# A change to a kernel

A Trainium2 kernel in raw Bass. Each change is traced through the code before it is run; then its result is given, and at the end why.

## The inputs

From the reference program:

~~~python
kernel_name = 'mk_gnn_preln_d4_gnn_r8_241e1e'
~~~

The reference program's inputs, by name, type and shape:

~~~text
x: float32 [12500, 32]
src: int32 [212500]
dst: int32 [212500]
edge_attr_3: float32 [212500, 3]
edge_weight: float32 [212500]
L0_gnn_W: float32 [64, 32]
L0_gnn_b: float32 [32]
L2_gnn_w1: float32 [1, 64]
L2_gnn_b1: float32 [64]
L2_gnn_w2: float32 [64, 384]
L2_gnn_b2: float32 [384]
L3_gnn_W: float32 [32, 32]
L3_gnn_bias: float32 [32]
~~~

## The kernel

This version passes the check below. Parts that the changes do not touch are left out, as marked.

~~~python
import concourse.bass as bass
from concourse import mybir
from contextlib import ExitStack
from math import pi, sqrt
fp32 = mybir.dt.float32
bf16 = mybir.dt.bfloat16
i32 = mybir.dt.int32
ALU = mybir.AluOpType
ACT = mybir.ActivationFunctionType
AX = mybir.AxisListType.X
P = 128
N, F = 12500, 32
E = 212500
J = -(-N // P)
NP = P * J
C = 32
ITERS = -(-E // (P * C * 2))
T = ITERS * 2 * C
# ... lines 19 to 31 stand in the diff
def gnn_program(nc, x, src, dst, attr, weight, w_sage, b_sage, w1, b1, w2, b2, w_gcn, b_gcn, out):
    ctx = ExitStack()
    def sb(name, shape, dt=fp32):
# ... lines 35 to 39 left out
    def dram(name, shape, dt=fp32):
        return nc.dram_tensor(name, shape, dt, kind="Internal").ap()
    with ctx:
        table = [dram(f"node_table{k}", (NP, F)) for k in range(4)]
        scans = {k: dram(f"edge_scans{k}", (EP + 1, F)) for k in (0, 2, 3)}
        spread = dram("edge_spread", (EP + NP, F))
        carried = {k: dram(f"carried{k}", (NP + P, F)) for k in (0, 2, 3)}
        cursor = dram("cursor", (NP + P, 1))
        records = dram("records", (EP, REC))
        part = [dram(f"source_sums{k}", (NP + P, FM)) for k in range(TABLES)]
        src_i = sb("src_i", [P, T + C], i32)
        wgt = sb("wgt", [P, T + C])
        dst_f = sb("dst_f", [P, T])
        same = sb("same", [P, T])
        rvec = sb("rvec", [P, T, 3])
        share_a = sb("share_a", [P, 2 * T])
        lo, hi = share_a[:, 0:T], share_a[:, T:2 * T]
        share_b = sb("share_b", [P, 3328])
        zeros = share_b[:, :]
        xs = sb("xs", [P, J, F])
        hn = sb("hn", [P, J, F])
        ag = sb("ag", [P, J, F])
        tmp = sb("tmp", [P, J * FM])
        tmpv = tmp[:, 0:J * F].rearrange("p (j f) -> p j f", f=F)
        got = sb("got", [P, 2, C, F])
        xT = sb("xT", [P, 2, F, W1])
        keep = sb("keep", [P, 2, F, W1])
        sc = sb("sc", [P, 2, F, W1])
        rows = sb("rows", [P, 2, C, F])
        dst_i = rows[:, :, :, :].rearrange("p h t f -> p (h t f)").bitcast(i32)[:, 0:T]
        idx = sb("idx", [P, 2, C], i32)
        idxf = sb("idxf", [P, 2, C])
# ... lines 72 to 77 stand in the diff
        widx_f = sb("widx_f", [P, C])
        VEC, PAIR = 6 * MUL, 2 * MUL
        red = share_a[:, 0:2 * C * VEC].rearrange("p (h t q) -> p h t q", h=2, q=VEC)
# ... lines 81 to 100 left out
        lower = sb("lower", [P, P])
# ... lines 102 to 108 left out
        dump = sb("dump", [P, 1])
        cnt = sb("cnt", [P, J])
        run = sb("run", [P, J])
# ... lines 112 to 117 left out
        last_i = sb("last_i", [P, J], i32)
        rcnt = sb("rcnt", [P, J])
        isd = sb("isd", [P, J])
        st1 = sb("st1", [P, J])
        st2 = sb("st2", [P, J])
        st3 = sb("st3", [P, J])
# ... lines 124 to 127 left out
        cidx = sb("cidx", [P, 1], i32)
        dst0_i = sb("dst0_i", [P, 1], i32)
# ... lines 130 to 133 left out
        node_i = sb("node_i", [P, 1], i32)
        place = sb("place", [P, 1])
# ... lines 136 to 140 left out
        carry = sb("carry", [P, F])
        head = sb("head", [P, F])
        stage = share_c[:, 0:NB * 2 * F].rearrange("p (j f) -> p j f", j=NB)
# ... lines 144 to 146 left out
        b_sage_s = sb("b_sage_s", [P, F])
        b_gcn_s = sb("b_gcn_s", [P, F])
        pbc = [pb(f"pbc{k}") for k in range(2)]
        pr = [pb(f"pr{k}") for k in range(4)]
        pm = [pb(f"pm{k}") for k in range(2)]
        hist = pr[0][:, 0:J]
        S = {}
        def s(name):
            if name not in S:
                S[name] = sem(name)
            return S[name]
        def past(value):
            return not isinstance(value, int) or value > 0
        def steps(eng, body):
# ... lines 161 to 170 stand in the diff
            def step(self, it):
                self.it, self.n = it, 0
            def do(self, ins, wait_now=True):
                self.n += 1
                ins.then_inc(s(self.name), 1)
                if wait_now:
                    self.now()
                return self.n
            def now(self, n=None):
                self.eng.wait_ge(s(self.name), self.it * self.per + (self.n if n is None else n) + self.before)
        def node_rows(t):
            return t.rearrange("(p j) f -> p (j f)", p=P)
        ZERO_RUNS = [(spread[0:EP, :].rearrange("(p t) f -> p (t f)", p=P), T * F)]
# ... lines 184 to 187 left out
        ZEROED = sum(-(-n // 3328) for _, n in ZERO_RUNS) + 3
        block = ctx.enter_context(nc.Block())
# ... lines 190 to 206 stand in the diff
            sp.dma_start(b_gcn_s[:, :], b_gcn.rearrange("(a f) -> a f", a=1).broadcast_to([P, F])).then_inc(s("weights_in"), 16)
# ... lines 208 to 221 left out
            def store_scans(k):
                view = scans[k][0:EP, :].rearrange("(p t) f -> p t f", t=T)
                def body(it):
                    for h in range(2):
                        sp.wait_ge(s(f"rows_ready_{h}"), OLD[k] + it + 1)
                        sp.dma_start(view[:, bass.ds(it * (2 * C) + h * C, C), :], rows[:, h, :, :]).then_inc(s(f"rows_stored_{h}"), 16)
                steps(sp, body)
            def load_carried(k):
# ... lines 230 to 237 stand in the diff
            store_table(1)
            sp.wait_ge(s("starts_sent"), 16 * J)
            sp.wait_ge(s("heads_in"), 16)
            sp.dma_start(spread[0:EP, :].rearrange("(p t) f -> p t f", t=T)[:, 0, :], head[:, :]).then_inc(s("heads_stored"), 16)
            sp.wait_ge(s("heads_stored"), 16)
# ... lines 243 to 267 stand in the diff
            pool.memset(upper[:, :], 1.0).then_inc(s("const0"), 1)
            pool.memset(lower[:, :], 1.0).then_inc(s("const0"), 1)
# ... lines 270 to 281 left out
            with pool.If(pool.value_load(unsorted[0:1, 0:1], min_val=0, max_val=1)):
                pool.wait_ge(s("sort_cursors_stored"), 16)
# ... lines 284 to 290 stand in the diff
                    pool.indirect_dma_start(cursor, bass.IndirectOffsetOnAxis(ap=target_i[:, :], axis=0), next_place[:, :], None).then_inc(s("sort_moved"), 16)
# ... lines 292 to 304 stand in the diff
                steps(pool, body)
            def gather_ends(k):
# ... lines 307 to 324 stand in the diff
                    for t in range(C):
# ... lines 326 to 341 left out
            for k in (2, 3):
                gather_edges(k)
# ... lines 344 to 359 stand in the diff
                nc.scalar.activation(idx[:, h, :], src_i[:, bass.ds(it * (2 * C) + h * C, C)], ACT.Copy).then_inc(s(f"idx_ready{k}_{h}"), 1)
                if k == 2:
                    if past((2 * it + h - 1) * (C // G)):
# ... lines 363 to 382 stand in the diff
                        set_keep(k, it, h)
                        turn_in(k, it, h, f"got{k}", 16 * C)
# ... lines 385 to 407 stand in the diff
                        act.wait_ge(s(f"srcf_used_{h}"), it)
                    nc.scalar.activation(idxf[:, h, :], src_i[:, bass.ds(it * (2 * C) + h * C, C)], ACT.Copy).then_inc(s(f"srcf_ready_{h}"), 1)
                    set_keep(1, it, h)
                    turn_in(1, it, h, "spread_in", 16)
                for h in range(2):
                    for q in range(TABLES):
                        if past((2 * it + h - 1) * (16 * C // TABLES)):
                            act.wait_ge(s(f"added_{q}"), (2 * it + h - 1) * (16 * C // TABLES))
                    for g in range(C // (2 * G)):
                        if past((2 * it + h) * (C // G) + 2 * g + 2):
                            act.wait_ge(s("eq_used"), (2 * it + h) * (C // G) + 2 * g + 2)
# ... lines 419 to 431 stand in the diff
                got_sums = pm[b % 2][:, 0:2 * G * PAIR].rearrange("p (t k u) -> p t k u", k=2, u=MUL)
# ... lines 433 to 435 left out
            def layer2(it):
                for h in range(2):
# ... lines 438 to 446 left out
                    for g in range(C // G):
# ... lines 448 to 463 left out
                        nc.scalar.activation(hid[0:HID, g % 2, :], pbc[g % 2][0:HID, :], ACT.Relu, bias=b1c[:, :], scale=w1c[:, :]).then_inc(s("hid_ready"), 1)
                    pair_sums(it, h, 2)
# ... lines 466 to 472 stand in the diff
        def _(pe):
# ... lines 474 to 493 left out
            def histogram(it):
                for h in range(2):
                    for g in range(C // G):
                        n = (2 * it + h) * (C // G) + g
                        pe.wait_ge(s("onehots"), n + 1)
                        for c in range(G):
                            first = h == 0 and g == 0 and c == 0 and isinstance(it, int)
                            ins = nc.tensor.matmul(hist, one_hi[:, g % 2, c, :], one_lo[:, g % 2, c, :], start=first, stop=True, skip_group_check=True)
# ... lines 502 to 505 left out
            nc.tensor.matmul(pm[1][:, 0:P], dst_f[:, 0:1].broadcast_to([P, P]), ident[:, :], start=True, stop=True).then_inc(s("firsts_ps"), 1)
            def carry_product(k):
# ... lines 508 to 514 stand in the diff
                            pe.wait_ge(s(f"finished{k}"), it)
                        for n in range(NB // 2):
                            bank, at = pr[2 * half + n // 4], n % 4
                            ins = nc.tensor.matmul(bank[0:width, at * P:(at + 1) * P], stage[:, half * (NB // 2) + n, 0:width], ident[:, :], start=True, stop=True)
                        ins.then_inc(s(f"turned_ps{k}"), 1)
                        pe.wait_ge(s(f"turned_sb{k}"), 4 * it + 2 * half + 2)
                        for n in range(NB // 2):
# ... lines 522 to 528 stand in the diff
                for h in range(2):
                    pe.wait_ge(s(f"srcf_ready_{h}"), it + 1)
# ... lines 531 to 603 left out
        def _(dve):
# ... lines 605 to 615 left out
            ch.do(V.memset(xT[:, :, :, :], 0.0), False)
# ... lines 617 to 645 stand in the diff
            ch.do(V.tensor_copy(dump[:, :], dump_i[:, :]), False)
# ... lines 647 to 668 left out
            before_sort = ch.n
# ... lines 670 to 678 stand in the diff
                    V.tensor_tensor(one_hi[:, 0, :, :], bc(hi[:, cols], [P, G, P], 2), bc(pif[:, :], [P, G, P], 1), ALU.is_equal)
                    V.tensor_tensor(one_lo[:, 0, :, :], bc(lo[:, cols], [P, G, J], 2), bc(ji[:, :], [P, G, J], 1), ALU.is_equal).then_inc(s("sort_onehots"), 1)
# ... lines 681 to 732 left out
            ch.do(V.tensor_tensor(same[:, 1:T], dst_f[:, 1:T], dst_f[:, 0:T - 1], ALU.is_equal))
# ... lines 734 to 748 stand in the diff
                for h in range(2):
                    for g in range(C // G):
                        n = (2 * it + h) * (C // G) + g
                        if past(n - 1):
                            dve.wait_ge(s("counted"), n - 1)
# ... lines 754 to 760 stand in the diff
            ch.do(V.tensor_copy(cnt[:, :], hist))
# ... lines 762 to 781 left out
            ch.do(V.tensor_scalar(cidx_f[:, :], cidx_f[:, :], 0.0, None, ALU.is_equal), False)
            ch.do(V.tensor_tensor(cidx_t[:, :], dst_f[:, 0:1], dump[:, :], ALU.subtract))
# ... lines 784 to 879 stand in the diff
            ch.do(V.tensor_tensor(rt, rvec[:, :, 1], rvec[:, :, 1], ALU.mult))
# ... lines 881 to 883 left out
            dve.sem_inc(s("norm2"), 1)
# ... lines 885 to 888 left out
            dve.sem_inc(s("degree"), 1)
# ... lines 890 to 908 left out
            ch.do(V.tensor_scalar(c_vec, pick(0), norm1 * y0 / sqrt(3), None, ALU.mult), False)
# ... lines 910 to 915 stand in the diff
            FINISH, HALF, FINISH_AT = 9, 3 + C + C // 2, 4
            c2.per = 2 * (HALF + FINISH)
            def finish_messages(it, h):
# ... lines 919 to 940 left out
# ... lines 941 to 956 stand in the diff
                c2.before = 0 if isinstance(it, int) else -FINISH
                for h in range(2):
# ... lines 959 to 969 left out
                    for t in range(C + 2):
# ... lines 971 to 989 left out
                        if t >= 3 and t % 2 == 1 or t == C + 1:
                            a = t - 3
# ... lines 992 to 1026 stand in the diff
    import concourse.bacc as bacc
# ... lines 1028 to 1039 left out
~~~

## The check

Each version is built for the chip and then run in the instruction-level simulator with its race detector on. The run must end, and the outputs must be finite and agree with the reference within bounds. A version can fail by a data race, a semaphore race, a deadlock, NaN or inf, wrong values, a read of memory that it has not written, or a refusal by the build. The simulator fills memory that was never written with NaN and refuses most reads of bytes that still belong to an earlier tile.

## Change 1, to the kernel above

~~~diff
--- before.py
+++ after.py
@@ -19,13 +19,14 @@
 EP = P * T
 W1 = C + 1
 FM = F + 1
-TABLES = 8
+TABLES = 4
 REC = 6
 PARTS = 4
 G = 4
 HID = 64
 MUL = 8
 NB = 14
+BLOCKS = J // NB
 TURN = {0: 1, 2: 2, 3: 3}
 OLD = {k: (TURN[k] - 1) * ITERS for k in TURN}
 EPS = 1e-5
@@ -72,6 +73,7 @@
         msg = share_a[:, 0:2 * C * FM].rearrange("p (h t f) -> p h t f", h=2, f=FM)
         sums = share_b[:, 0:2 * C * FM].rearrange("p (h t f) -> p h t f", h=2, f=FM)
         share_c = sb("share_c", [P, 15 * C * MUL])
+        part_in = [tmp, share_a, share_b, share_c]
         eq = share_c[:, 0:2 * G * P].rearrange("p (h q) -> p h q", h=2)
         earlier = share_c[:, 2 * G * P:3 * G * P]
         dup = sb("dup", [P, C])
@@ -161,10 +163,6 @@
             body(0)
             with eng.Fori(1, ITERS) as it:
                 body(it)
-        def body_steps(eng, body):
-            body(0)
-            with eng.Fori(1, J // NB) as it:
-                body(it)
         class Chain:
             def __init__(self, eng, name, per_step=0, before=0):
                 self.eng, self.name, self.per, self.n, self.before, self.it = eng, name, per_step, 0, before, 0
@@ -190,17 +188,19 @@
         @block.sync
         def _(sp):
             sp.wait_ge(s("pads_set"), 6)
-            full, rest = E // T, E % T
-            for name, tile, src_ap in (("dst_in", dst_i, dst), ("src_in", src_i, src), ("wgt_in", wgt, weight)):
-                sp.dma_start(tile[0:full, 0:T], src_ap[0:full * T].rearrange("(p t) -> p t", t=T)).then_inc(s(name), 16)
-                sp.dma_start(tile[full:full + 1, 0:rest], src_ap[full * T:E].rearrange("(p t) -> p t", p=1)).then_inc(s(name), 16)
-            rv = rvec[:, :, :].rearrange("p t c -> p (t c)")
-            sp.dma_start(rv[0:full, :], attr[0:full * T, :].rearrange("(p t) c -> p (t c)", t=T)).then_inc(s("attr_in"), 16)
-            sp.dma_start(rv[full:full + 1, 0:3 * rest], attr[full * T:E, :].rearrange("(p t) c -> p (t c)", p=1)).then_inc(s("attr_in"), 16)
+            def load_padded(name, tile, src_ap, width):
+                full, rest = src_ap.shape[0] // width, src_ap.shape[0] % width
+                most = full // 16 * 16
+                for a, b in ((0, most), (most, full)):
+                    sp.dma_start(tile[a:b, 0:width], src_ap[a * width:b * width].rearrange("(p t) -> p t", t=width)).then_inc(s(name), 16)
+                sp.dma_start(tile[full:full + 1, 0:rest], src_ap[full * width:].rearrange("(p t) -> p t", p=1)).then_inc(s(name), 16)
             nfull, nrest = N // J, N % J
             xv = xs[:, :, :].rearrange("p j f -> p (j f)")
-            sp.dma_start(xv[0:nfull, :], x[0:nfull * J, :].rearrange("(p j) f -> p (j f)", j=J)).then_inc(s("x_in"), 16)
-            sp.dma_start(xv[nfull:nfull + 1, 0:nrest * F], x[nfull * J:N, :].rearrange("(p j) f -> p (j f)", p=1)).then_inc(s("x_in"), 16)
+            load_padded("x_in", xv, x.rearrange("n f -> (n f)"), J * F)
+            load_padded("dst_in", dst_i, dst, T)
+            load_padded("src_in", src_i, src, T)
+            load_padded("wgt_in", wgt, weight, T)
+            load_padded("attr_in", rvec[:, :, :].rearrange("p t c -> p (t c)"), attr.rearrange("e c -> (e c)"), 3 * T)
             sp.dma_start(w_sage_s[:, :], w_sage).then_inc(s("weights_in"), 16)
             sp.dma_start(w_gcn_s[:, :], w_gcn.rearrange("o i -> i o"), allow_slow_non_contiguous=True).then_inc(s("weights_in"), 16)
             sp.dma_start(b_sage_s[:, :], b_sage.rearrange("(a f) -> a f", a=1).broadcast_to([P, F])).then_inc(s("weights_in"), 16)
@@ -230,8 +230,9 @@
                 sp.wait_ge(s("carry_sent"), 16 * TURN[k])
                 sp.dma_start(tmp[:, 0:J * F], node_rows(carried[k][0:NP, :])).then_inc(s("carried_in"), 16)
             def store_table(k):
-                sp.wait_ge(s("normed"), k + 1)
-                sp.dma_start(node_rows(table[k]), hn[:, :, :].rearrange("p j f -> p (j f)")).then_inc(s("table_stored"), 16)
+                for b in range(BLOCKS):
+                    sp.wait_ge(s("normed"), BLOCKS * k + b + 1)
+                    sp.dma_start(table[k].rearrange("(p j) f -> p j f", p=P)[:, b * NB:(b + 1) * NB, :], hn[:, b * NB:(b + 1) * NB, :]).then_inc(s("table_stored"), 16)
             store_table(0)
             store_scans(0)
             load_carried(0)
@@ -243,25 +244,26 @@
             view = spread[0:EP, :].rearrange("(p t) f -> p t f", t=T)
             def load_spread(it):
                 for h in range(2):
-                    if past(it):
-                        sp.wait_ge(s(f"turned_in1_{h}"), it)
+                    sp.wait_ge(s(f"turned_in_{h}"), ITERS + it)
                     sp.dma_start(got[:, h, :, :], view[:, bass.ds(it * (2 * C) + h * C, C), :]).then_inc(s(f"spread_in_{h}"), 16)
             steps(sp, load_spread)
             sp.wait_ge(s("adds_done"), 1)
             for k in range(TABLES):
-                if k >= 1:
-                    sp.wait_ge(s("part_added"), k)
-                sp.dma_start(tmp[:, 0:J * FM], node_rows(part[k][0:NP, :])).then_inc(s("part_in"), 16)
+                sp.dma_start(part_in[k][:, 0:J * FM], node_rows(part[k][0:NP, :])).then_inc(s(f"part_in{k}"), 16)
             store_table(2)
             store_scans(2)
             load_carried(2)
             store_table(3)
             store_scans(3)
             load_carried(3)
-            sp.wait_ge(s("x_done"), 1)
-            sp.dma_start(out[0:nfull * J, :].rearrange("(p j) f -> p (j f)", j=J), xv[0:nfull, :]).then_inc(s("out_stored"), 16)
-            sp.dma_start(out[nfull * J:N, :].rearrange("(p j) f -> p (j f)", p=1), xv[nfull:nfull + 1, 0:nrest * F]).then_inc(s("out_stored"), 16)
-            sp.wait_ge(s("out_stored"), 32)
+            for b in range(BLOCKS):
+                lo_c, hi_c = b * NB * F, (b + 1) * NB * F
+                sp.wait_ge(s("x_done"), b + 1)
+                sp.dma_start(out[0:nfull * J, :].rearrange("(p j) f -> p (j f)", j=J)[:, lo_c:hi_c], xv[0:nfull, lo_c:hi_c]).then_inc(s("out_stored"), 16)
+                if lo_c < nrest * F:
+                    top = min(hi_c, nrest * F)
+                    sp.dma_start(out[nfull * J:N, :].rearrange("(p j) f -> p (j f)", p=1)[:, lo_c:top], xv[nfull:nfull + 1, lo_c:top]).then_inc(s("out_stored"), 16)
+            sp.wait_ge(s("out_stored"), 16 * (BLOCKS + -(-nrest // NB)))
         @block.gpsimd
         def _(pool):
             pool.memset(ident[:, :], 0.0).then_inc(s("const0"), 1)
@@ -284,7 +286,7 @@
                 with pool.Fori(0, T) as t:
                     pool.wait_ge(s("sort_staged"), t + 1)
                     pool.sem_inc(s("pool_passed"), 1)
-                    pool.indirect_dma_start(place[:, :], None, cursor, bass.IndirectOffsetOnAxis(ap=node_i[:, :], axis=0)).then_inc(s("sort_cursor_in"), 16)
+                    pool.indirect_dma_start(place[:, :], None, cursor[0:NP, :], bass.IndirectOffsetOnAxis(ap=node_i[:, :], axis=0)).then_inc(s("sort_cursor_in"), 16)
                     pool.wait_ge(s("sort_placed"), t + 1)
                     pool.sem_inc(s("pool_passed"), 1)
                     pool.indirect_dma_start(records, bass.IndirectOffsetOnAxis(ap=place_i[:, :], axis=0), rec[:, :], None).then_inc(s("sort_moved"), 16)
@@ -292,13 +294,13 @@
                     pool.wait_ge(s("sort_moved"), 32 * (t + 1))
                     pool.sem_inc(s("pool_passed"), 1)
             def gather_edges(k):
-                pool.wait_ge(s("table_stored"), 16 * (k + 1))
+                pool.wait_ge(s("table_stored"), 16 * BLOCKS * (k + 1))
                 def body(it):
                     for h in range(2):
                         pool.wait_ge(s(f"idx_ready{k}_{h}"), it + 1)
                         pool.sem_inc(s("pool_passed"), 1)
-                        if past(it):
-                            pool.wait_ge(s(f"turned_in{k}_{h}"), it)
+                        if past(k * ITERS + it):
+                            pool.wait_ge(s(f"turned_in_{h}"), k * ITERS + it)
                         pool.sem_inc(s("pool_passed"), 1)
                         for t in range(C):
                             pool.indirect_dma_start(got[:, h, t, :], None, table[k], bass.IndirectOffsetOnAxis(ap=idx[:, h, t:t + 1], axis=0)).then_inc(s(f"got{k}_{h}"), 16)
@@ -307,18 +309,20 @@
                 for h in range(2):
                     pool.wait_ge(s(f"rows_stored_{h}"), 16 * (OLD[k] + ITERS))
                 pool.wait_ge(s("carry_ready"), TURN[k])
-                pool.indirect_dma_start(carried[k], bass.IndirectOffsetOnAxis(ap=cidx[:, :], axis=0), carry[:, :], None).then_inc(s("carry_sent"), 16)
                 if k == 0:
                     pool.wait_ge(s("places_ready"), 2)
                     pool.wait_ge(s("zeros_stored"), 16 * ZEROED)
+                pool.indirect_dma_start(carried[k], bass.IndirectOffsetOnAxis(ap=cidx[:, :], axis=0), carry[:, :], None).then_inc(s("carry_sent"), 16)
                 for j in range(J):
-                    pool.indirect_dma_start(ag[:, j, :], None, scans[k], bass.IndirectOffsetOnAxis(ap=last_i[:, j:j + 1], axis=0)).then_inc(s("ends_in"), 16)
-            pool.wait_ge(s("zeros_stored"), 16 * ZEROED)
+                    pool.indirect_dma_start(ag[:, j, :], None, scans[k], bass.IndirectOffsetOnAxis(ap=last_i[:, j:j + 1], axis=0)).then_inc(s(f"ends_in_{j // NB}"), 16)
             gather_edges(0)
             gather_ends(0)
-            pool.wait_ge(s("table_stored"), 16 * 2)
-            pool.indirect_dma_start(head[:, :], None, table[1], bass.IndirectOffsetOnAxis(ap=dst0_i[:, :], axis=0)).then_inc(s("heads_in"), 16)
             for j in range(J):
+                if j % NB == 0:
+                    pool.wait_ge(s("normed"), BLOCKS + j // NB + 1)
+                if j == J - NB:
+                    pool.wait_ge(s("table_stored"), 16 * BLOCKS * 2)
+                    pool.indirect_dma_start(head[:, :], None, table[1], bass.IndirectOffsetOnAxis(ap=dst0_i[:, :], axis=0)).then_inc(s("heads_in"), 16)
                 pool.indirect_dma_start(spread, bass.IndirectOffsetOnAxis(ap=first_i[:, j:j + 1], axis=0), hn[:, j, :], None).then_inc(s("starts_sent"), 16)
             def add_sums(it):
                 for h in range(2):
@@ -344,16 +348,18 @@
                 gather_ends(k)
         @block.scalar
         def _(act):
-            act.wait_ge(s("zeros_set"), 1)
-            for k in (0, 2, 3):
-                act.dma_start(scans[k][EP:EP + 1, :], zeros[0:1, 0:F]).then_inc(s("zeros_stored"), 16)
-            for view, n in ZERO_RUNS:
-                for a in range(0, n, 3328):
-                    b = min(n, a + 3328)
-                    act.dma_start(view[:, a:b], zeros[:, 0:b - a]).then_inc(s("zeros_stored"), 16)
-            def root(k):
-                act.wait_ge(s("var"), k + 1)
-                nc.scalar.activation(st3[:, :], st2[:, :], ACT.Sqrt).then_inc(s("std"), 1)
+            def store_zeros():
+                act.wait_ge(s("zeros_set"), 1)
+                for k in (0, 2, 3):
+                    act.dma_start(scans[k][EP:EP + 1, :], zeros[0:1, 0:F]).then_inc(s("zeros_stored"), 16)
+                for view, n in ZERO_RUNS:
+                    for a in range(0, n, 3328):
+                        b = min(n, a + 3328)
+                        act.dma_start(view[:, a:b], zeros[:, 0:b - a]).then_inc(s("zeros_stored"), 16)
+            def root(k, b):
+                js = slice(b * NB, (b + 1) * NB)
+                act.wait_ge(s("var"), BLOCKS * k + b + 1)
+                nc.scalar.activation(st3[:, js], st2[:, js], ACT.Sqrt).then_inc(s("std"), 1)
             def stage_idx(k, it, h):
                 if past(it * (16 * C)):
                     act.wait_ge(s(f"got{k}_{h}"), it * (16 * C))
@@ -363,20 +369,22 @@
                         act.wait_ge(s("w_spread"), (2 * it + h - 1) * (C // G))
                     nc.scalar.activation(idxf[:, h, :], wgt[:, bass.ds(it * (2 * C) + h * C, C)], ACT.Copy).then_inc(s(f"w_ready_{h}"), 1)
             def set_keep(k, it, h):
-                if past(it):
-                    act.wait_ge(s(f"scanned{k}_{h}"), it)
+                if past(k * ITERS + it):
+                    act.wait_ge(s(f"scanned_{h}"), k * ITERS + it)
                 nc.scalar.activation(keep[:, h, :, 1:W1], same[:, bass.ds(it * (2 * C) + h * C, C)].unsqueeze(1).broadcast_to([P, F, C]),
-                                     ACT.Copy).then_inc(s(f"keep_ready{k}_{h}"), 1)
+                                     ACT.Copy).then_inc(s(f"keep_ready_{h}"), 1)
             def turn_in(k, it, h, source, per):
                 act.wait_ge(s(f"{source}_{h}"), (it + 1) * per)
-                nc.scalar.activation(xT[:, h, :, 1:W1], got[:, h, :, :].rearrange("p t f -> p f t"), ACT.Copy).then_inc(s(f"turned_in{k}_{h}"), 1)
+                nc.scalar.activation(xT[:, h, :, 1:W1], got[:, h, :, :].rearrange("p t f -> p f t"), ACT.Copy).then_inc(s(f"turned_in_{h}"), 1)
             def turn_out(k, it, h):
-                act.wait_ge(s(f"scanned{k}_{h}"), it + 1)
+                act.wait_ge(s(f"scanned_{h}"), k * ITERS + it + 1)
                 if past(OLD[k] + it):
                     act.wait_ge(s(f"rows_stored_{h}"), (OLD[k] + it) * 16)
                 nc.scalar.activation(rows[:, h, :, :], sc[:, h, :, 1:W1].rearrange("p f t -> p t f"), ACT.Copy).then_inc(s(f"rows_ready_{h}"), 1)
             def sum_sources(k):
                 stage_idx(k, 0, 0)
+                if k == 0:
+                    store_zeros()
                 def body(it):
                     for h in range(2):
                         stage_idx(k, it + h, 1 - h)
@@ -385,23 +393,27 @@
                         turn_out(k, it, h)
                 steps(act, body)
             def dense(k, width):
-                def body(it):
+                for it in range(BLOCKS):
                     for half in range(2):
-                        a = half * (NB // 2)
                         act.wait_ge(s(f"turned_ps{k}"), 2 * it + half + 1)
                         if past(2 * it + half):
                             act.wait_ge(s(f"product{k}"), 2 * it + half)
                         for b in range(2):
                             m = (4, 3)[b]
                             nc.scalar.activation(turned[0:width, b * 4 * P:(b * 4 + m) * P], pr[2 * half + b][0:width, 0:m * P], ACT.Copy).then_inc(s(f"turned_sb{k}"), 1)
-                body_steps(act, body)
-            root(0)
-            act.wait_ge(s("src_in"), 32)
+                    if k == 0:
+                        root(1, it)
+            for b in range(BLOCKS):
+                root(0, b)
+            act.wait_ge(s("src_in"), 48)
             act.wait_ge(s("same_ready"), 1)
             sum_sources(0)
             dense(0, 2 * F)
-            root(1)
             act.wait_ge(s("zeros_stored"), 16 * ZEROED)
+            act.wait_ge(s("norm2"), 1)
+            nc.scalar.activation(share_b[:, 0:T], share_a[:, 0:T], ACT.Sqrt).then_inc(s("norm"), 1)
+            act.wait_ge(s("degree"), 1)
+            nc.scalar.activation(isd[:, :], rcnt[:, :], ACT.Sqrt).then_inc(s("degree_root"), 1)
             def layer1(it):
                 for h in range(2):
                     if past(it):
@@ -419,13 +431,10 @@
                         nc.scalar.activation(sums[:, h, g * 2 * G:(g + 1) * 2 * G, :].rearrange("p t f -> p (t f)"),
                                              pm[g % 2][:, 0:2 * G * FM], ACT.Copy).then_inc(s(f"sums_ready_{h}"), 1)
             steps(act, layer1)
-            root(2)
-            act.wait_ge(s("norm2"), 1)
-            nc.scalar.activation(share_b[:, 0:T], share_a[:, 0:T], ACT.Sqrt).then_inc(s("norm"), 1)
-            act.wait_ge(s("degree"), 1)
-            nc.scalar.activation(isd[:, :], rcnt[:, :], ACT.Sqrt).then_inc(s("degree_root"), 1)
+            for b in range(BLOCKS):
+                root(2, b)
             act.wait_ge(s("weights_in"), 16 * 8)
-            act.wait_ge(s("wgt_in"), 32)
+            act.wait_ge(s("wgt_in"), 48)
             stage_idx(2, 0, 0)
             def pair_sums(it, h, b):
                 act.wait_ge(s("pairs_summed"), (2 * it + h) * (C // (2 * G)) + b + 1)
@@ -466,7 +475,8 @@
             steps(act, layer2)
             pair_sums(ITERS - 1, 1, 3)
             turn_out(2, ITERS - 1, 1)
-            root(3)
+            for b in range(BLOCKS):
+                root(3, b)
             sum_sources(3)
             dense(3, F)
         @block.tensor
@@ -508,7 +518,7 @@
                 pe.wait_ge(s("tails"), TURN[k])
                 nc.tensor.matmul(pm[0][:, 0:F], joins[:, :], tails[:, :], start=True, stop=True).then_inc(s("carry_ps"), 1)
             def dense(k, width, w):
-                def body(it):
+                for it in range(BLOCKS):
                     pe.wait_ge(s(f"staged{k}"), it + 1)
                     for half in range(2):
                         if past(it):
@@ -522,7 +532,6 @@
                             a = half * (NB // 2) + n
                             ins = nc.tensor.matmul(pm[0][:, a * F:(a + 1) * F], turned[0:width, n * P:(n + 1) * P], w, start=True, stop=True)
                         ins.then_inc(s(f"product{k}"), 1)
-                body_steps(pe, body)
             carry_product(0)
             dense(0, 2 * F, w_sage_s[:, :])
             def layer1(it):
@@ -617,29 +626,32 @@
             ch.do(V.memset(sc[:, :, :, :], 0.0))
             def bc(ap, shape, axis):
                 return ap.unsqueeze(axis).broadcast_to(shape)
-            NJF = [P, J, F]
-            def layernorm(k, scaled=False):
-                ch.do(V.tensor_reduce(st1[:, :], xs[:, :, :], AX, ALU.add))
-                ch.do(V.tensor_scalar(st1[:, :], st1[:, :], 1.0 / F, None, ALU.mult))
-                ch.do(V.tensor_tensor(tmpv, xs[:, :, :], bc(st1[:, :], NJF, 2), ALU.subtract))
-                ch.do(V.tensor_tensor(hn[:, :, :], tmpv, tmpv, ALU.mult))
-                ch.do(V.tensor_reduce(st2[:, :], hn[:, :, :], AX, ALU.add))
-                ch.do(V.tensor_scalar(st2[:, :], st2[:, :], 1.0 / F, EPS, ALU.mult, ALU.add))
+            NJF, BN = [P, J, F], [P, NB, F]
+            def layernorm(k, b):
+                js = slice(b * NB, (b + 1) * NB)
+                ch.do(V.tensor_reduce(st1[:, js], xs[:, js, :], AX, ALU.add))
+                ch.do(V.tensor_scalar(st1[:, js], st1[:, js], 1.0 / F, None, ALU.mult))
+                ch.do(V.tensor_tensor(tmpv[:, js, :], xs[:, js, :], bc(st1[:, js], BN, 2), ALU.subtract))
+                ch.do(V.tensor_tensor(hn[:, js, :], tmpv[:, js, :], tmpv[:, js, :], ALU.mult))
+                ch.do(V.tensor_reduce(st2[:, js], hn[:, js, :], AX, ALU.add))
+                ch.do(V.tensor_scalar(st2[:, js], st2[:, js], 1.0 / F, EPS, ALU.mult, ALU.add))
                 dve.sem_inc(s("var"), 1)
-                dve.wait_ge(s("std"), k + 1)
-                ch.do(V.reciprocal(st3[:, :], st3[:, :]))
-                ch.do(V.tensor_tensor(hn[:, :, :], tmpv, bc(st3[:, :], NJF, 2), ALU.mult))
-                ch.do(V.tensor_scalar(hn[:, :, :], hn[:, :, :], 0.0, None, ALU.max))
+                dve.wait_ge(s("std"), BLOCKS * k + b + 1)
+                ch.do(V.reciprocal(st3[:, js], st3[:, js]))
+                if k == 3:
+                    ch.do(V.tensor_tensor(st3[:, js], st3[:, js], isd[:, js], ALU.mult))
                 if k == 2:
-                    ch.do(V.tensor_copy(tmpv, hn[:, :, :]))
+                    BM = [P, NB, MUL]
+                    ch.do(V.scalar_tensor_tensor(hn[:, js, 0:MUL], tmpv[:, js, 0:MUL], 0.0, bc(st3[:, js], BM, 2), ALU.max, ALU.mult), False)
                     for c, i in enumerate((2, 0, 1)):
-                        ch.do(V.tensor_copy(hn[:, :, MUL * (c + 1):MUL * (c + 2)], tmpv[:, :, MUL + i:F:3]), c == 2)
-                if k == 3:
-                    ch.do(V.tensor_tensor(hn[:, :, :], hn[:, :, :], bc(isd[:, :], NJF, 2), ALU.mult))
+                        ch.do(V.scalar_tensor_tensor(hn[:, js, MUL * (c + 1):MUL * (c + 2)], tmpv[:, js, MUL + i:F:3], 0.0, bc(st3[:, js], BM, 2), ALU.max, ALU.mult), c == 2)
+                else:
+                    ch.do(V.scalar_tensor_tensor(hn[:, js, :], tmpv[:, js, :], 0.0, bc(st3[:, js], BN, 2), ALU.max, ALU.mult))
                 dve.sem_inc(s("normed"), 1)
-            dve.wait_ge(s("x_in"), 32)
-            layernorm(0)
-            dve.wait_ge(s("dst_in"), 32)
+            dve.wait_ge(s("x_in"), 48)
+            for b in range(BLOCKS):
+                layernorm(0, b)
+            dve.wait_ge(s("dst_in"), 48)
             dve.wait_ge(s("const1"), 7)
             ch.do(V.tensor_copy(ji[:, :], ji_i[:, :]), False)
             ch.do(V.tensor_copy(pif[:, :], pi_i[:, :]), False)
@@ -670,9 +682,9 @@
             with dve.If(dve.value_load(unsorted[0:1, 0:1], min_val=0, max_val=1)):
                 cs = Chain(dve, "dve_sort")
                 main, ch = ch, cs
-                dve.wait_ge(s("src_in"), 32)
-                dve.wait_ge(s("wgt_in"), 32)
-                dve.wait_ge(s("attr_in"), 32)
+                dve.wait_ge(s("src_in"), 48)
+                dve.wait_ge(s("wgt_in"), 48)
+                dve.wait_ge(s("attr_in"), 48)
                 split(dst_i)
                 def count(n):
                     cols = bass.ds(n * G, G)
@@ -734,15 +746,15 @@
             dve.sem_inc(s("same_ready"), 1)
             split(dst_i)
             def scan(chain, k, it, h):
-                dve.wait_ge(s(f"keep_ready{k}_{h}"), it + 1)
+                dve.wait_ge(s(f"keep_ready_{h}"), k * ITERS + it + 1)
                 chain.do(V.tensor_copy(xT[:, h, :, 0], sc[:, 1 - h, :, C]))
                 if k != 1:
                     if past(OLD[k] + it):
                         dve.wait_ge(s(f"rows_ready_{h}"), OLD[k] + it)
                 ins = V.tensor_tensor_scan(sc[:, h, :, :].rearrange("p f t -> p (f t)"), keep[:, h, :, :].rearrange("p f t -> p (f t)"),
                                            xT[:, h, :, :].rearrange("p f t -> p (f t)"), 0.0, ALU.mult, ALU.add)
-                ins.then_inc(s(f"scanned{k}_{h}"), 1)
-                dve.wait_ge(s(f"scanned{k}_{h}"), it + 1)
+                ins.then_inc(s(f"scanned_{h}"), 1)
+                dve.wait_ge(s(f"scanned_{h}"), k * ITERS + it + 1)
             c0 = Chain(dve, "dve_layer0", per_step=2)
             def layer0(it):
                 c0.step(it)
@@ -754,7 +766,7 @@
                         cols = bass.ds(it * (2 * C) + h * C + g * G, G)
                         V.tensor_tensor(one_hi[:, g % 2, :, :], bc(hi[:, cols], [P, G, P], 2), bc(pif[:, :], [P, G, P], 1), ALU.is_equal)
                         V.tensor_tensor(one_lo[:, g % 2, :, :], bc(lo[:, cols], [P, G, J], 2), bc(ji[:, :], [P, G, J], 1), ALU.is_equal).then_inc(s("onehots"), 1)
-                    dve.wait_ge(s(f"turned_in0_{h}"), it + 1)
+                    dve.wait_ge(s(f"turned_in_{h}"), it + 1)
                     scan(c0, 0, it, h)
             steps(dve, layer0)
             dve.wait_ge(s("counted"), 2 * ITERS * (C // G))
@@ -784,96 +796,37 @@
             ch.do(V.tensor_tensor(cidx_t[:, :], cidx_t[:, :], cidx_f[:, :], ALU.mult))
             ch.do(V.tensor_tensor(cidx_t[:, :], cidx_t[:, :], dump[:, :], ALU.add))
             ch.do(V.tensor_copy(cidx[:, :], cidx_t[:, :]))
-            def finish_sums(k):
+            def send_carries():
                 ch.do(V.tensor_copy(tails[:, :], sc[:, 1, :, C]))
                 dve.sem_inc(s("tails"), 1)
+            def finish_carries(k):
                 dve.wait_ge(s("carry_ps"), TURN[k])
                 V.tensor_copy(carry[:, :], pm[0][:, 0:F]).then_inc(s("carry_ready"), 1)
                 dve.wait_ge(s("carried_in"), 16 * TURN[k])
-                dve.wait_ge(s("ends_in"), 16 * J * TURN[k])
-                ch.do(V.tensor_tensor(ag[:, :, :], ag[:, :, :], tmpv, ALU.add))
-            def dense(k, finish):
-                cd = Chain(dve, f"dve_dense{k}", per_step=3)
-                def body(it):
-                    cd.step(it)
-                    js = bass.ds(it * NB, NB)
-                    if k == 0:
-                        V.tensor_copy(stage[:, :, 0:F], hn[:, js, :])
-                        V.tensor_copy(stage[:, :, F:2 * F], ag[:, js, :]).then_inc(s(f"staged{k}"), 1)
-                    else:
-                        V.tensor_copy(stage[:, :, 0:F], ag[:, js, :]).then_inc(s(f"staged{k}"), 1)
-                    dve.wait_ge(s(f"product{k}"), 2 * it + 2)
-                    finish(cd, it, js)
-                body_steps(dve, body)
-            finish_sums(0)
+            def node_sums(k, b):
+                js = slice(b * NB, (b + 1) * NB)
+                dve.wait_ge(s(f"ends_in_{b}"), 16 * NB * TURN[k])
+                ch.do(V.tensor_tensor(ag[:, js, :], ag[:, js, :], tmpv[:, js, :], ALU.add))
+                return js
+            tb = share_c[:, NB * 4 * F:NB * 5 * F].rearrange("p (j f) -> p j f", f=F)
+            pmv = pm[0][:, 0:NB * F].rearrange("p (j f) -> p j f", f=F)
+            def relu_dense(k, b, js, bias):
+                dve.wait_ge(s(f"product{k}"), 2 * b + 2)
+                ch.do(V.tensor_tensor(tb, pmv, bc(bias[:, :], BN, 1), ALU.add))
+                ch.do(V.scalar_tensor_tensor(xs[:, js, :], tb, 0.0, xs[:, js, :], ALU.max, ALU.add))
+                dve.sem_inc(s(f"finished{k}"), 1)
+            send_carries()
+            finish_carries(0)
             ch.do(V.tensor_scalar(rcnt[:, :], cnt[:, :], 1.0, None, ALU.max))
             ch.do(V.reciprocal(rcnt[:, :], rcnt[:, :]))
-            ch.do(V.tensor_tensor(ag[:, :, :], ag[:, :, :], bc(rcnt[:, :], NJF, 2), ALU.mult))
             dve.wait_ge(s("weights_in"), 16 * 8)
-            BN = [P, NB, F]
-            tb = tmp[:, 0:NB * F].rearrange("p (j f) -> p j f", f=F)
-            pmv = pm[0][:, 0:NB * F].rearrange("p (j f) -> p j f", f=F)
-            def sage(cd, it, js):
-                cd.do(V.tensor_tensor(tb, pmv, bc(b_sage_s[:, :], BN, 1), ALU.add))
-                cd.do(V.tensor_scalar(tb, tb, 0.0, None, ALU.max))
-                cd.do(V.tensor_tensor(xs[:, js, :], xs[:, js, :], tb, ALU.add))
-                dve.sem_inc(s("finished0"), 1)
-            dense(0, sage)
-            layernorm(1)
-            dve.wait_ge(s("wgt_in"), 32)
-            ch.do(V.memset(sc[:, 1, :, C], 0.0))
-            c1 = Chain(dve, "dve_layer1", per_step=0)
-            PER1 = 2 * (1 + 2 + (C // G) * 3 + 5)
-            c1.per = PER1
-            def layer1(it):
-                c1.step(it)
-                for h in range(2):
-                    dve.wait_ge(s(f"turned_in1_{h}"), it + 1)
-                    scan(c1, 1, it, h)
-                    cols = bass.ds(it * (2 * C) + h * C, C)
-                    if past((2 * it + h - 1) * (C // G)):
-                        dve.wait_ge(s("eq_used"), (2 * it + h - 1) * (C // G))
-                    c1.do(V.tensor_tensor(msg[:, h, :, 0:F], sc[:, h, :, 1:W1].rearrange("p f t -> p t f"), bc(wgt[:, cols], [P, C, F], 2), ALU.mult), False)
-                    c1.do(V.tensor_copy(msg[:, h, :, F], wgt[:, cols]))
-                    dve.sem_inc(s(f"msg_ready_{h}"), 1)
-                    dve.wait_ge(s(f"srcf_ready_{h}"), it + 1)
-                    for g in range(C // G):
-                        n = (2 * it + h) * (C // G) + g
-                        dve.wait_ge(s("src_spread"), n + 1)
-                        if past(n - 1):
-                            dve.wait_ge(s("eq_used"), n - 1)
-                        eqv = eq[:, g % 2, :].rearrange("p (c q) -> p c q", q=P)
-                        c1.do(V.tensor_tensor(eqv, pbc[g % 2][:, :].rearrange("p (c q) -> p c q", q=P),
-                                              bc(idxf[:, h, g * G:(g + 1) * G], [P, G, P], 2), ALU.is_equal))
-                        dve.sem_inc(s("eq_ready"), 1)
-                        ev = earlier[:, :].rearrange("p (c q) -> p c q", q=P)
-                        c1.do(V.tensor_tensor(ev, eqv, bc(lower[:, :], [P, G, P], 1), ALU.mult))
-                        c1.do(V.tensor_reduce(dup[:, g * G:(g + 1) * G], ev, AX, ALU.add), g == C // G - 1)
-                    c1.do(V.tensor_scalar(widx_f[:, :], idxf[:, h, :], dump[:, :], None, ALU.subtract), False)
-                    c1.do(V.tensor_scalar(dup[:, :], dup[:, :], 0.0, None, ALU.is_equal))
-                    c1.do(V.tensor_tensor(widx_f[:, :], widx_f[:, :], dup[:, :], ALU.mult))
-                    c1.do(V.tensor_scalar(widx_f[:, :], widx_f[:, :], dump[:, :], None, ALU.add))
-                    for q in range(TABLES):
-                        if past((2 * it + h - 1) * (16 * C // TABLES)):
-                            dve.wait_ge(s(f"added_{q}"), (2 * it + h - 1) * (16 * C // TABLES))
-                    c1.do(V.tensor_copy(idx[:, h, :], widx_f[:, :]))
-                    dve.sem_inc(s(f"targets_ready_{h}"), 1)
-                    dve.sem_inc(s(f"srcf_used_{h}"), 1)
-                assert c1.n == PER1, c1.n
-            steps(dve, layer1)
-            sfm = tmp[:, 0:J * FM].rearrange("p (j f) -> p j f", f=FM)
-            ch.do(V.memset(ag[:, :, :], 0.0), False)
-            ch.do(V.memset(st1[:, :], 0.0))
-            for k in range(TABLES):
-                dve.wait_ge(s("part_in"), 16 * (k + 1))
-                ch.do(V.tensor_tensor(ag[:, :, :], ag[:, :, :], sfm[:, :, 0:F], ALU.add), False)
-                ch.do(V.tensor_tensor(st1[:, :], st1[:, :], sfm[:, :, F], ALU.add))
-                dve.sem_inc(s("part_added"), 1)
-            ch.do(V.tensor_tensor(hn[:, :, :], hn[:, :, :], bc(st1[:, :], NJF, 2), ALU.mult))
-            ch.do(V.tensor_tensor(ag[:, :, :], ag[:, :, :], hn[:, :, :], ALU.subtract))
-            ch.do(V.tensor_tensor(xs[:, :, :], xs[:, :, :], ag[:, :, :], ALU.add))
-            layernorm(2)
-            dve.wait_ge(s("attr_in"), 32)
+            for b in range(BLOCKS):
+                js = node_sums(0, b)
+                V.tensor_copy(stage[:, :, 0:F], hn[:, js, :])
+                V.tensor_tensor(stage[:, :, F:2 * F], ag[:, js, :], bc(rcnt[:, js], BN, 2), ALU.mult).then_inc(s("staged0"), 1)
+                relu_dense(0, b, js, b_sage_s)
+                layernorm(1, b)
+            dve.wait_ge(s("attr_in"), 48)
             rt = share_b[:, 0:T]
             ra = share_a[:, 0:T]
             ch.do(V.tensor_tensor(ra, rvec[:, :, 0], rvec[:, :, 0], ALU.mult), False)
@@ -910,6 +863,64 @@
             ch.do(V.tensor_scalar(fr[0:HID + 1, 0:MUL, 0, :], pick(2), -norm1 * quad, None, ALU.mult))
             ch.do(V.tensor_tensor(c_vec, c_vec, fr[0:HID + 1, 0:MUL, 0, :], ALU.add))
             dve.sem_inc(s("w2_ready"), 1)
+            dve.wait_ge(s("wgt_in"), 48)
+            ch.do(V.memset(sc[:, 1, :, C], 0.0))
+            c1 = Chain(dve, "dve_layer1", per_step=0)
+            PER1 = 2 * (1 + 2 + (C // G) * 3 + 5)
+            c1.per = PER1
+            def layer1(it):
+                c1.step(it)
+                for h in range(2):
+                    dve.wait_ge(s(f"turned_in_{h}"), ITERS + it + 1)
+                    scan(c1, 1, it, h)
+                    cols = bass.ds(it * (2 * C) + h * C, C)
+                    if past((2 * it + h - 1) * (C // G)):
+                        dve.wait_ge(s("eq_used"), (2 * it + h - 1) * (C // G))
+                    c1.do(V.tensor_tensor(msg[:, h, :, 0:F], sc[:, h, :, 1:W1].rearrange("p f t -> p t f"), bc(wgt[:, cols], [P, C, F], 2), ALU.mult), False)
+                    c1.do(V.tensor_copy(msg[:, h, :, F], wgt[:, cols]))
+                    dve.sem_inc(s(f"msg_ready_{h}"), 1)
+                    dve.wait_ge(s(f"srcf_ready_{h}"), it + 1)
+                    for g in range(C // G):
+                        n = (2 * it + h) * (C // G) + g
+                        dve.wait_ge(s("src_spread"), n + 1)
+                        if past(n - 1):
+                            dve.wait_ge(s("eq_used"), n - 1)
+                        eqv = eq[:, g % 2, :].rearrange("p (c q) -> p c q", q=P)
+                        c1.do(V.tensor_tensor(eqv, pbc[g % 2][:, :].rearrange("p (c q) -> p c q", q=P),
+                                              bc(idxf[:, h, g * G:(g + 1) * G], [P, G, P], 2), ALU.is_equal))
+                        dve.sem_inc(s("eq_ready"), 1)
+                        ev = earlier[:, :].rearrange("p (c q) -> p c q", q=P)
+                        c1.do(V.tensor_tensor(ev, eqv, bc(lower[:, :], [P, G, P], 1), ALU.mult))
+                        c1.do(V.tensor_reduce(dup[:, g * G:(g + 1) * G], ev, AX, ALU.add), g == C // G - 1)
+                    c1.do(V.tensor_scalar(widx_f[:, :], idxf[:, h, :], dump[:, :], None, ALU.subtract), False)
+                    c1.do(V.tensor_scalar(dup[:, :], dup[:, :], 0.0, None, ALU.is_equal))
+                    c1.do(V.tensor_tensor(widx_f[:, :], widx_f[:, :], dup[:, :], ALU.mult))
+                    c1.do(V.tensor_scalar(widx_f[:, :], widx_f[:, :], dump[:, :], None, ALU.add))
+                    for q in range(TABLES):
+                        if past((2 * it + h - 1) * (16 * C // TABLES)):
+                            dve.wait_ge(s(f"added_{q}"), (2 * it + h - 1) * (16 * C // TABLES))
+                    c1.do(V.tensor_copy(idx[:, h, :], widx_f[:, :]))
+                    dve.sem_inc(s(f"targets_ready_{h}"), 1)
+                    dve.sem_inc(s(f"srcf_used_{h}"), 1)
+                assert c1.n == PER1, c1.n
+            steps(dve, layer1)
+            part_0 = part_in[0][:, 0:J * FM].rearrange("p (j f) -> p j f", f=FM)
+            for k in range(TABLES):
+                sfm = part_in[k][:, 0:J * FM].rearrange("p (j f) -> p j f", f=FM)
+                dve.wait_ge(s(f"part_in{k}"), 16)
+                if k == 0:
+                    continue
+                if k == 1:
+                    ch.do(V.tensor_tensor(ag[:, :, :], part_0[:, :, 0:F], sfm[:, :, 0:F], ALU.add), False)
+                    ch.do(V.tensor_tensor(st1[:, :], part_0[:, :, F], sfm[:, :, F], ALU.add))
+                else:
+                    ch.do(V.tensor_tensor(ag[:, :, :], ag[:, :, :], sfm[:, :, 0:F], ALU.add), False)
+                    ch.do(V.tensor_tensor(st1[:, :], st1[:, :], sfm[:, :, F], ALU.add))
+            ch.do(V.tensor_tensor(hn[:, :, :], hn[:, :, :], bc(st1[:, :], NJF, 2), ALU.mult))
+            ch.do(V.tensor_tensor(ag[:, :, :], ag[:, :, :], hn[:, :, :], ALU.subtract))
+            ch.do(V.tensor_tensor(xs[:, :, :], xs[:, :, :], ag[:, :, :], ALU.add))
+            for b in range(BLOCKS):
+                layernorm(2, b)
             ch.do(V.memset(sc[:, 1, :, C], 0.0))
             CV = [P, C, 3, MUL]
             c2 = Chain(dve, "dve_layer2")
@@ -941,16 +952,16 @@
                 c2.now(added)
                 c2.do(V.tensor_tensor(m1, fr, fr2, ALU.add), False)
                 yield
-                dve.wait_ge(s(f"keep_ready2_{h}"), it + 1)
+                dve.wait_ge(s(f"keep_ready_{h}"), 2 * ITERS + it + 1)
                 whole = c2.do(V.tensor_copy(xT[:, h, :, 0], sc[:, 1 - h, :, C]), False)
                 yield
                 if past(OLD[2] + it):
                     dve.wait_ge(s(f"rows_ready_{h}"), OLD[2] + it)
                 c2.now(whole)
                 V.tensor_tensor_scan(sc[:, h, :, :].rearrange("p f t -> p (f t)"), keep[:, h, :, :].rearrange("p f t -> p (f t)"),
-                                     xT[:, h, :, :].rearrange("p f t -> p (f t)"), 0.0, ALU.mult, ALU.add).then_inc(s(f"scanned2_{h}"), 1)
+                                     xT[:, h, :, :].rearrange("p f t -> p (f t)"), 0.0, ALU.mult, ALU.add).then_inc(s(f"scanned_{h}"), 1)
                 yield
-                dve.wait_ge(s(f"scanned2_{h}"), it + 1)
+                dve.wait_ge(s(f"scanned_{h}"), 2 * ITERS + it + 1)
                 yield
             def layer2(it):
                 c2.step(it)
@@ -992,35 +1003,36 @@
                             dve.wait_ge(s("r_used"), (2 * it + h) * C + a + 2)
                             reduced[a] = c2.do(V.tensor_reduce(red[:, h, a:a + 2, :].rearrange("p t q -> p (t q)"),
                                                                prod[:, a % 4:a % 4 + 2, :].rearrange("p s (q v) -> p (s q) v", v=MUL), AX, ALU.add), t == C + 1)
-                    dve.sem_inc(s(f"turned_in2_{h}"), 1)
+                    dve.sem_inc(s(f"turned_in_{h}"), 1)
                 assert c2.n == c2.per - (FINISH if isinstance(it, int) else 0), c2.n
             steps(dve, layer2)
             c2.step(ITERS)
             for _ in finish_messages(ITERS - 1, 1):
                 pass
-            finish_sums(2)
-            ch.do(V.tensor_tensor(xs[:, :, 0:MUL], xs[:, :, 0:MUL], ag[:, :, 0:MUL], ALU.add), False)
-            for c, i in enumerate((2, 0, 1)):
-                ch.do(V.tensor_tensor(xs[:, :, MUL + i:F:3], xs[:, :, MUL + i:F:3], ag[:, :, MUL * (c + 1):MUL * (c + 2)], ALU.add), c == 2)
-            layernorm(3)
+            send_carries()
+            finish_carries(2)
+            for b in range(BLOCKS):
+                js = node_sums(2, b)
+                ch.do(V.tensor_tensor(xs[:, js, 0:MUL], xs[:, js, 0:MUL], ag[:, js, 0:MUL], ALU.add), False)
+                for c, i in enumerate((2, 0, 1)):
+                    ch.do(V.tensor_tensor(xs[:, js, MUL + i:F:3], xs[:, js, MUL + i:F:3], ag[:, js, MUL * (c + 1):MUL * (c + 2)], ALU.add), c == 2)
+                layernorm(3, b)
             ch.do(V.memset(sc[:, 1, :, C], 0.0))
             c3 = Chain(dve, "dve_layer3", per_step=2)
             def layer3(it):
                 c3.step(it)
                 for h in range(2):
-                    dve.wait_ge(s(f"turned_in3_{h}"), it + 1)
+                    dve.wait_ge(s(f"turned_in_{h}"), 3 * ITERS + it + 1)
                     scan(c3, 3, it, h)
             steps(dve, layer3)
-            finish_sums(3)
-            ch.do(V.tensor_tensor(ag[:, :, :], ag[:, :, :], hn[:, :, :], ALU.add))
-            ch.do(V.tensor_tensor(ag[:, :, :], ag[:, :, :], bc(isd[:, :], NJF, 2), ALU.mult))
-            def gcn(cd, it, js):
-                cd.do(V.tensor_tensor(tb, pmv, bc(b_gcn_s[:, :], BN, 1), ALU.add))
-                cd.do(V.tensor_scalar(tb, tb, 0.0, None, ALU.max))
-                cd.do(V.tensor_tensor(xs[:, js, :], xs[:, js, :], tb, ALU.add))
-                dve.sem_inc(s("finished3"), 1)
-            dense(3, gcn)
-            dve.sem_inc(s("x_done"), 1)
+            send_carries()
+            finish_carries(3)
+            for b in range(BLOCKS):
+                js = node_sums(3, b)
+                ch.do(V.tensor_tensor(ag[:, js, :], ag[:, js, :], hn[:, js, :], ALU.add))
+                V.tensor_tensor(stage[:, :, 0:F], ag[:, js, :], bc(isd[:, js], BN, 2), ALU.mult).then_inc(s("staged3"), 1)
+                relu_dense(3, b, js, b_gcn_s)
+                dve.sem_inc(s("x_done"), 1)
 _INS = ["x", "src", "dst", "edge_attr_3", "edge_weight", "L0_gnn_W", "L0_gnn_b", "L2_gnn_w1", "L2_gnn_b1", "L2_gnn_w2", "L2_gnn_b2", "L3_gnn_W", "L3_gnn_bias"]
 def kernel(**inputs):
     import numpy as np
~~~

### Trace

1. Hunks in order.
 - Constants: `TABLES` 8 to 4, new `BLOCKS = J // NB`.
 - `part_in = [tmp, share_a, share_b, share_c]`; `body_steps` is removed.
 - SP: `load_padded` (three DMAs per input), `store_table` by blocks, `load_spread` wait, per-table `part_in{k}`, `out` by blocks.
 - Pool: `cursor[0:NP, :]`, merged `turned_in_{h}`, the carried scatter after the zero wait, `ends_in_{b}`, starts by block.
 - ACT: `store_zeros` later, `root(k, b)`, merged `scanned_{h}` and `keep_ready_{h}`, unrolled dense, norm and degree roots before layer 1.
 - PE: dense unrolled.
 - DVE: `layernorm(k, b)`, dense fused by block, `tb` moved to `share_c`, attribute and weight setup before layer 1, part sums, last layers by block.

2. Numbers. J = 98, NP = 12544, ITERS = 26, T = 1664, FM = 33, NB = 14, BLOCKS = 7 exactly. `J * FM` = 3234. The four `part_in` buffers have 3234, 3328, 3328 and 15*32*8 = 3840 columns. All hold a table. No allocation grows.

3. `load_padded`. For x the width is 3136 and the length 400000: full = 127, rest = 1728 = 54*32. The DMAs cover rows 0:112, 112:127 and 127. For dst the width is 1664: full = 127, rest = 1172. For attr 4992 gives 127 and 3516. No slice is empty, so each sends 3*16 = 48. Printed waits on `x_in`, `dst_in`, `src_in`, `wgt_in` and `attr_in` say 48. Waiting for the full total fits the Trainium skill's DMA page, by which two DMAs in flight on one semaphore can fill a smaller count. Whether lines 208 to 221 still use `full`, `rest` or `rv` is left out.

4. Can the merged `turned_in_{h}` be met by a wrong increment? ACT gives 26 for k=0 and 26 for k=1, DVE gives 26 through `dve.sem_inc(s(f"turned_in_{h}"), 1)`, and ACT gives 26 for k=3. DVE's first increment follows its own wait for `ITERS + it + 1` = 52. ACT's k=3 increments need `got3`, which Pool issues after `table_stored` 16*7*4 = 448, so after layer 2. Pool's waits are k=2: 52+it, k=3: 78+it. SP's first spread load waits 26, when all layer-0 reads of `got` are over. The producers never overlap.

5. `scanned_{h}` is incremented only by DVE, in order. `set_keep(1, 0, h)` waits 26, `set_keep(2, 0, h)` 52, `set_keep(3, 0, h)` 78: all earlier scans, none of the phase that needs this keep. A middle trip, k=2 with it=10, waits 62, which iteration 9 gives. `keep_ready_{h}` is matched at k*26+it+1 on both sides. No cycle there.

6. Late zeros. `store_zeros` now comes after `same_ready`. Who needs zeros earlier? The scatter to `carried[0]`, the read of row `scans[0][EP]`, the scatters to `spread` and the adds to `part` all follow Pool's `zeros_stored` wait in `gather_ends(0)`. `gather_edges(0)` reads only `table[0]`. Is `share_b` overwritten while those DMAs read it? DVE's first printed write is `rt`, after `ends_in_0`, whose DMAs Pool issues after that wait. ACT's write follows its own wait. Use of `share_b` by the unsorted branch, lines 681 to 732, is left out.

7. Does moving the scatter behind `places_ready` 2 deadlock? DVE waits `carried_in`, which needs that scatter, which needs `places_ready`. Before the change DVE's `finish_sums(0)` waited for `ends_in`, whose DMAs also came after `places_ready` 2, and the DVE code right above it, from the copy of `hist` into `cnt`, is unchanged, so those increments precede the wait. It closes.

8. Block semaphores. `ends_in_{b}` gets 14*16 = 224 per turn; the waits are 224, 448 and 672. The next turn's increments need `carry_ready` at the next value, sent after DVE has consumed the previous one. `normed` for k=1 is 8 to 14. At j=0 Pool waits 8, at j=42 it waits 11, at j=84 it waits 14 and then `table_stored` 224 before the `head` gather. Each scatter reads a finished `hn` block; DVE then writes other blocks only. The next write to all of `hn` follows the part loads, hence `adds_done`.

9. Fused dense, trip b=0. DVE adds `ag` and `tmpv`, copies `hn` and the scaled `ag` to `stage`, and increments `staged0` with the second write; VectorE is a strict FIFO. PE transposes, ACT fills `turned`, PE writes `pm[0]` (448 columns, one bank). DVE waits `product0` 2, adds the bias to `tb`, updates `xs`, increments `finished0`, and runs `layernorm(1, 0)`. ACT's `root(1, 0)` waits `var` 8 and gives `std` 8. At b=3 these are `product0` 8 and `var` 11; at b=6, 14 and 14. ACT reaches `root(1, it)` after both halves, so neither engine holds the other. Stage reuse follows `product0`, whose matmuls come after the transposes.

10. Does `tb` hit live bytes? It is columns 1792:2240 of `share_c`; `stage` is 0:896. `turned` needs 7*128 = 896 columns; its declaration is left out. `tmp` is not touched by `tb` now, so carried rows of later blocks survive, and `layernorm(1, b)` writes only its own slice of `tmpv` after `node_sums` read it.

11. Arithmetic. `max(tmp, 0) * st3` equals relu of the normalised value since st3 is positive; for k=3 `st3 * isd` is also positive. The k=2 permutation reads `tmpv` and writes `hn`, with no aliasing; the last `ch.do` waits for the whole chain count. `max(tb, 0) + xs` is in place, element for element. One PSUM input (`pmv`) goes to an instruction whose other input is SBUF, which the skill's PSUM page allows.

12. Setup moved before layer 1. ACT after dense(0) waits `zeros_stored`, `norm2` and `degree`; DVE produces these after `layernorm(1, 6)`. `hi` and `lo` in `share_a` are dead after layer 0. DVE reads the norms before `msg` and `sums` reuse the buffers. `isd` comes from `rcnt` after the last sage use. The weight results must last through layer 1 and the part loads; `fr` is scratch, but the storage of `c_vec` is on left-out lines. `share_c` as its home would clash with `eq` and `part_in[3]`; nothing printed shows that.

13. Part loads. `adds_done` follows the adds; they need `sums_ready`, which needs PE's reads of `msg` and `eq`, and `targets_ready`, which follows DVE's reads of `earlier`. So `share_a`, `share_b`, `share_c` and `tmp` are quiet when the four DMAs write, provided `adds_done` (left out) waits for add completions, as reading `part` requires. k=0 continues and k=1 adds tables 0 and 1, so nothing unwritten is read. ACT enters layer 2 only after `root(2, 6)`, `var` 21, after these sums. `added_q` waits scale to 128 per half: 8 DMAs of 16.

14. Output. `lo_c` = 0, 448, 896 and 1344 are below 1728, so four tail stores plus seven main ones; the wait is 16*(7+4) = 176. `top` at b=3 is 1728. `x_done` b+1 follows the waited `xs` write of that block. `cursor[0:NP, :]` keeps offset 0; `node_i` staging is left out.

15. Weighing. No printed line gives a fault. The riskiest new access is the DMA into `share_a`, `share_b` and `share_c` after layer 1, closed by `sp.wait_ge(s("adds_done"), 1)`. The remaining risk lies in `c_vec`'s home, scratch in the unsorted branch, and names used on left-out SP lines. The forecast is a pass.

Verdict before the run: it passes the check (chance of passing: 79 in 100).

### Result

The version passed the check.

## Why change 1 passed

A near version failed with a data race:

~~~text
RaceCondition: Single-core race (core 0)
WRITE(carried0) without proper synchronization with prior op WRITE(carried0) that updates zeros_stored to 384, but this WRITE only waited on zeros_stored >= 0. Both are SDMA packets (numbered per (queue, engine) ring, over the whole run, in the order their producers registered them): prior is packets on HWDGE queue of Activation (qActDynamicHW) engines 0,1,2,3,4,5,6,7,8,9,10,11,12,13,14,15 (#23 on engine 0); current is packet #1664 on SWDGE queue 0 (qPoolDynamic) engine 0: different DMA queues, and nothing but a waited semaphore orders packets across queues. Remedy: wait the earlier DMA's sema [cut]
[cut]
~~~

From that version to this one:

~~~diff
--- before.py
+++ after.py
@@ -310,8 +310,8 @@
                     pool.wait_ge(s(f"rows_stored_{h}"), 16 * (OLD[k] + ITERS))
                 pool.wait_ge(s("carry_ready"), TURN[k])
-                pool.indirect_dma_start(carried[k], bass.IndirectOffsetOnAxis(ap=cidx[:, :], axis=0), carry[:, :], None).then_inc(s("carry_sent"), 16)
                 if k == 0:
                     pool.wait_ge(s("places_ready"), 2)
                     pool.wait_ge(s("zeros_stored"), 16 * ZEROED)
+                pool.indirect_dma_start(carried[k], bass.IndirectOffsetOnAxis(ap=cidx[:, :], axis=0), carry[:, :], None).then_inc(s("carry_sent"), 16)
                 for j in range(J):
                     pool.indirect_dma_start(ag[:, j, :], None, scans[k], bass.IndirectOffsetOnAxis(ap=last_i[:, j:j + 1], axis=0)).then_inc(s(f"ends_in_{j // NB}"), 16)
~~~

It holds because the first scatter into `carried[0]` still waits for the zero stores to that buffer. The change moves those stores into `store_zeros()`, run on the Activation queue inside `sum_sources(0)`. It also drops Pool's `wait_ge(s("zeros_stored"), 16 * ZEROED)` before `gather_edges(0)`. In the kernel before the change, that early wait covered the scatter. Here the wait in `gather_ends` covers it, since the scatter now stands below `pool.wait_ge(s("zeros_stored"), 16 * ZEROED)`.

The near version has the scatter above that wait. Its message names two writes of `carried0`. The prior one, on the Activation queue, takes `zeros_stored` to 384 = 24 × 16. The current one, on the Pool queue, had waited only for `zeros_stored >= 0`. Packet #1664 matches 26 × 2 × 32 = 1664 edge gathers issued first, if numbering starts at 0 with one packet each on engine 0. A zero store landing late could erase a carry; that outcome is not run.

The deciding rule is in the message and in the Trainium skill's DMA page: nothing orders DMAs on different queues except a waited completion semaphore. The `if k == 0` is enough, because one full wait covers all the zero stores, any to `carried[2]` and `carried[3]` included (most of `ZERO_RUNS` is left out).

On a chip. No chip run of this version is shown, and a pass in the simulator leaves that open.

The trace in hindsight. The forecast was right. Step 6 decided it: it lists "The scatter to `carried[0]`" first among the accesses behind Pool's `zeros_stored` wait, the pair the near version's message names. Step 7 tests the same move for deadlock. Step 12 has a slip without effect on the verdict: it says DVE produces `zeros_stored`, `norm2` and `degree` after `layernorm(1, 6)`, but `zeros_stored` is raised by the zero-store DMAs that ACT issues in `store_zeros()`; only the other two come from DVE.

The closing step ranks the DMAs into `share_a`, `share_b` and `share_c` as riskiest, while the near version broke at the scatter.

Steps 3, 6, 7, 10, 12, 13 and 14 rest partly on left-out lines: old SP names, the unsorted branch, who increments `places_ready`, the size of `turned`, the home of `c_vec`, `adds_done` and the staging of `node_i`. The pass settles these for the simulator only, and the unsorted branch only if the inputs take it.

To carry over. When initialising DMA stores move later, or an early wait for them is dropped, list each other write and read of the bytes they initialise and check that each follows a wait for the full completion count, by its own engine or by one whose later work it waits for.
